# A change to a kernel

A Trainium2 kernel in raw Bass. Each change is traced through the code before it is run; then its result is given, and at the end why.

## The inputs

From the reference program:

~~~python
kernel_name = 'mk_adj_preln_d2_adj_r2_2acc98'
~~~

The reference program's inputs, by name, type and shape:

~~~text
x: float32 [32, 256, 128]
adj: float32 [256, 256]
L0_gnn_Wg0: float32 [128, 128]
L0_gnn_bg0: float32 [128]
L0_gnn_Wg1: float32 [128, 128]
L0_gnn_bg1: float32 [128]
L0_gnn_Wih: float32 [4, 512, 128]
L0_gnn_Whh: float32 [4, 512, 128]
L0_gnn_bih: float32 [4, 512]
L0_gnn_bhh: float32 [4, 512]
L1_gnn_Wc: float32 [128, 128]
L1_gnn_bc: float32 [128]
L1_gnn_g1: float32 [128]
L1_gnn_be1: float32 [128]
L1_gnn_Wq: float32 [128, 128]
L1_gnn_Wk: float32 [128, 128]
L1_gnn_Wv: float32 [128, 128]
L1_gnn_Wo: float32 [128, 128]
L1_gnn_bo: float32 [128]
L1_gnn_g2: float32 [128]
L1_gnn_be2: float32 [128]
L1_gnn_W1: float32 [128, 256]
L1_gnn_b1: float32 [256]
L1_gnn_W2: float32 [256, 128]
L1_gnn_b2: float32 [128]
L1_gnn_g3: float32 [128]
L1_gnn_be3: float32 [128]
~~~

## The kernel

This version passes the check below. Parts that the changes do not touch are left out, as marked.

~~~python
from contextlib import ExitStack
import concourse.bass as bass
from concourse import mybir
# ... lines 4 to 9 stand in the diff
RMAX = bass.bass_isa.ReduceOp.max
P = 128
NB, T, D = 32, 256, 128
TILES = NB * T // P
UB = 2
UT = UB * T // P
UW = UB * T
UNITS = NB // UB
CHUNK = 8
EPS = 1e-5
SQUARINGS = 16
MAX_SKIP = 4
# ... lines 22 to 27 stand in the diff
LANES = 2
LSTM_TURNS = NB // (LANE_B * LANES)
def lane_steps():
    steps = []
    for p, nb in ((1, 2), (2, 4), (3, 4), (4, 8)):
        windows = T // p + (T // p) % 2
# ... lines 34 to 39 left out
    done = 0
# ... lines 41 to 48 left out
    def __init__(self, sem, per=1):
        self.sem, self.per = sem, per
    def start(self, engine):
        engine.sem_inc(self.sem, 2 * self.per)
    def done(self, unit, n=None):
        return unit * self.per + (2 * self.per + (self.per if n is None else n))
def build(nc, d, out):
    with ExitStack() as top:
        def sem(name):
            return top.enter_context(nc.semaphore(name))
        def count(name, per=1):
            return Count(sem(name), per)
        def sb(name, shape, dt=F32, ctx=top):
            return ctx.enter_context(nc.sbuf_tensor(name, shape, dt))
        ps = top.enter_context(nc.psum_tensor("ps", [P, 8, 512], F32))
# ... lines 64 to 68 left out
        ident = ident2[:, 0, 0:P]
# ... lines 70 to 84 left out
        BC, G1, BE1, BO, G2, BE2, B2, G3, BE3 = range(9)
# ... lines 86 to 93 left out
        def layernorm_stats(dve, act, base):
            if dve is not None:
                h = [bn[:, :, k] for k in range(6)]
                nc.vector.tensor_tensor(mean2[:], h[1], h[4], ALU.add)
                nc.vector.tensor_tensor(diff[:], h[1], h[4], ALU.subtract)
                nc.vector.tensor_tensor(m2[:], h[2], h[5], ALU.add).then_inc(stats, 1)
                dve.wait_ge(stats, base + 1)
                nc.vector.scalar_tensor_tensor(std[:], diff[:], 0.25, diff[:], ALU.mult, ALU.mult).then_inc(stats, 1)
                dve.wait_ge(stats, base + 2)
                nc.vector.scalar_tensor_tensor(var[:], m2[:], 1.0 / D, std[:], ALU.mult, ALU.add).then_inc(stats, 1)
                dve.wait_ge(stats, base + 3)
                nc.vector.tensor_scalar(var[:], var[:], EPS, None, ALU.add).then_inc(stats, 1)
                dve.wait_ge(stats, base + 5)
                nc.vector.reciprocal(rstd[:], std[:]).then_inc(stats, 1)
                dve.wait_ge(stats, base + 6)
                nc.vector.scalar_tensor_tensor(nmr[:], mean2[:], -0.5, rstd[:], ALU.mult, ALU.mult).then_inc(stats, 1)
            if act is not None:
# ... lines 111 to 123 stand in the diff
            nc.vector.scalar_tensor_tensor(mo[:, VAR, :], mo[:, SQ, :], 1.0 / D, mo[:, DIFF2, :], ALU.mult,
                                           ALU.add).then_inc(made.sem, 1)
        lstm_ctx = top.enter_context(ExitStack())
        Hhi = sb("Hhi", [P, NB, HS], F32R, lstm_ctx)
# ... lines 128 to 130 left out
        bias = sb("bias", [P, MAX_SKIP * 4], F32, lstm_ctx)
        with ExitStack() as ctx:
# ... lines 133 to 137 left out
            rowsum_b = sb("rowsum_b", [P, 2, T], F32, ctx)
            bias0 = sb("bias0", [P, UT, D], F32, ctx)
            S = sb("S", [P, 2, T], F32, ctx)
            M = sb("M", [P, 2, T], F32, ctx)
# ... lines 142 to 178 left out
            with nc.Block() as block:
# ... lines 180 to 195 left out
                def _(pool):
# ... lines 197 to 208 left out
                    for n, W in enumerate((WX, WH)):
                        hi, lo = (W[:, k, :, :].rearrange("p a b -> p (a b)") for k in range(2))
# ... lines 211 to 392 left out
        with ExitStack() as ctx:
# ... lines 394 to 412 left out
            with nc.Block() as block:
                @block.tensor
                def _(pe):
# ... lines 416 to 418 left out
                    def step(turn, L, n):
                        p, b0, nb, windows, t = STEPS[n]
                        N = width(n)
# ... lines 422 to 454 left out
                def _(act):
# ... lines 456 to 459 left out
                    dst = {I: "gi", F: "gf", G: "gg", O: "go"}
                    def step(turn, L, n):
                        p, b0, nb, windows, t = STEPS[n]
                        N = width(n)
                        act.wait_ge(cell_made[L].sem, cell_made[L].done(turn, n))
                        act.wait_ge(h_made[L].sem, h_made[L].done(turn, n))
                        for g in ((I, G, F, O) if t else (I, G, O)):
                            seen = recurrent(n + 1) if g == F else n + 1
                            act.wait_ge(gate_mm[L][g].sem, gate_mm[L][g].done(turn, seen))
                            a = nc.scalar.activation(buf[dst[g]][:, L, 0:N], ps[:, 4 * L + g, 0:N],
                                                     ACT.Tanh if g == G else ACT.Sigmoid,
                                                     bias=bias[:, 4 * (p - 1) + g:4 * (p - 1) + g + 1])
# ... lines 472 to 480 left out
                def _(dve):
# ... lines 482 to 484 left out
                    def step(turn, L, n):
                        p, b0, nb, windows, t = STEPS[n]
                        N = width(n)
# ... lines 488 to 501 left out
                        if t < p - 1:
                            h, hi, lo = v["h32"], hhi[:, L, 0:N], hlo[:, L, 0:N]
                        else:
                            h = v["h32"].rearrange("p (b w) -> p b w", b=nb)[:, :, 0:T // p]
                            hi, lo = (state(H, turn, L, n, t, T // p) for H in (Hhi, Hlo))
# ... lines 507 to 513 left out
        with ExitStack() as ctx:
# ... lines 515 to 518 left out
            with nc.Block() as block:
# ... lines 520 to 545 left out
                def _(pe):
                    h_turned.start(pe)
                    with pe.Fori(0, UNITS // 2) as g:
                        for s in range(2):
                            pe.wait_ge(sum_made.sem, sum_made.done(g, s + 1))
                            pe.wait_ge(x_added.sem, x_added.done(g - 1, s + 1))
                            for k in range(UT):
                                last = nc.tensor.transpose(
                                    ps[:, s, k * P:(k + 1) * P],
                                    h32[:, s, k // 2, (k % 2) * P:(k % 2 + 1) * P], ident)
                            last.then_inc(h_turned.sem, 1)
        lstm_ctx.close()
        X2 = sb("X2", [P, TILES, D])
        X2T = sb("X2T", [P, NB * T])
# ... lines 560 to 562 left out
        with ExitStack() as ctx:
            Wc, Wq, Wk, Wv, Wo = (sb(n, [P, D], F32, ctx) for n in ("Wc", "Wq", "Wk", "Wv", "Wo"))
            u = sb("u1", [P, 2, UT, D], F32, ctx)
            xpT = sb("xpT", [P, UW], F32, ctx)
            t1 = sb("t1", [P, UT, D], F32, ctx)
            z1 = sb("z1", [P, UT, D], F32, ctx)
            x1 = sb("x1", [P, UT, D], F32, ctx)
            x1b = sb("x1b", [P, 2, UT, D], F32, ctx)
            x1T = sb("x1T", [P, 2, UW], F32, ctx)
            bn1 = sb("bn1", [P, 2, UT, 6], F32, ctx)
# ... lines 573 to 584 stand in the diff
            y2 = sb("y2", [P, UT, D], F32, ctx)
            z2 = sb("z2", [P, UT, D], F32, ctx)
            x2 = sb("x2", [P, UT, D], F32, ctx)
            u1_made = count("u1_made")
            xp_mm = count("xp_mm")
            xp_out = count("xp_out")
# ... lines 591 to 597 stand in the diff
            x1_made = count("x1_made")
            x1b_made = count("x1b_made")
            x1T_mm = count("x1T_mm")
            x1T_out = count("x1T_out")
# ... lines 602 to 617 stand in the diff
            oT_mm = count("oT_mm")
# ... lines 619 to 625 stand in the diff
            att_loaded = sem("att_loaded")
            PS_T, PS_O, PS_G = 4, 6, 7
            def scores(s):
                return ps[:, 2 * (s % 2):2 * (s % 2) + 2, :].rearrange("p a (b c) -> p (a b) c", b=2)
            def head(j):
                return j // 2 + 2 * (j % 2)
            def walk(engine, body):
                body(0, 0, True, True)
                with engine.Fori(0, UNITS // 2 - 1) as g:
                    body(g * 2 + 1, 1, False, True)
                    body(g * 2 + 2, 0, False, True)
                body(UNITS - 1, 1, False, False)
            with nc.Block() as block:
                @block.sync
                def _(sp):
                    for W, n in ((Wc, "Wc"), (Wq, "Wq"), (Wk, "Wk"), (Wv, "Wv"), (Wo, "Wo")):
# ... lines 642 to 652 stand in the diff
                                                ALU.add).then_inc(ln_rstd[n].sem, 1)
# ... lines 654 to 683 stand in the diff
                        for k in range(UT):
                            tile = bass.ds(unit * UT + k, 1)
# ... lines 686 to 744 stand in the diff
                            last = nc.vector.bn_stats(bn1[:, n, k, :], src[:, k, :])
# ... lines 746 to 763 stand in the diff
                        moments(0, unit, t1)
                    def make_x1(unit, par):
                        dve.wait_ge(zb_made[0].sem, zb_made[0].done(unit))
                        dve.wait_ge(x1T_mm.sem, x1T_mm.done(unit - 1))
                        dve.wait_ge(x1b_made.sem, x1b_made.done(unit - 1))
                        nc.vector.scalar_tensor_tensor(x1[:].rearrange("p a b -> p (a b)"),
# ... lines 770 to 785 stand in the diff
                        nc.vector.reciprocal(rden[:].unsqueeze(2), acc[:, :, HD:HD + 1]).then_inc(rden_made.sem, 1)
                        dve.wait_ge(rden_made.sem, rden_made.done(unit, s + 1))
                        dve.wait_ge(oT_mm.sem, oT_mm.done(unit - 1))
                        nc.vector.tensor_tensor(o_sb[:, s, :].rearrange("p (h c) -> p h c", h=HEADS), acc[:, :, 0:HD],
                                                rden[:].unsqueeze(2).broadcast_to([P, HEADS, HD]),
                                                ALU.mult).then_inc(o_out.sem, 1)
# ... lines 792 to 850 stand in the diff
                        c.start(pe)
# ... lines 852 to 858 stand in the diff
                                                        LT[:, k, :], start=k == 0, stop=k == 1)
                        last.then_inc(xp_mm.sem, 1)
                    def conv(unit):
                        pe.wait_ge(xp_out.sem, xp_out.done(unit))
                        for k in range(UT):
                            last = nc.tensor.matmul(ps[:, PS_G, k * P:(k + 1) * P], xpT[:, k * P:(k + 1) * P], Wc[:],
                                                    start=True, stop=True)
                        last.then_inc(wc_mm.sem, 1)
                    def turn(src, unit, sem):
# ... lines 868 to 979 stand in the diff
        with ExitStack() as ctx:
            hid = sb("hid", [P, 2, 2, UW], F32, ctx)
            x2b = sb("x2b", [P, 2, UT, D], F32, ctx)
            y3 = sb("y3", [P, 2, UT, D], F32, ctx)
            z3 = sb("z3", [P, 2, UT, D], F32, ctx)
# ... lines 985 to 987 left out
            mo3 = sb("mo3", [P, 2, 6, UT], F32, ctx)
            ve3 = sb("ve3", [P, 2, UT], F32, ctx)
            rs3 = sb("rs3", [P, 2, UT], F32, ctx)
# ... lines 991 to 1002 left out
            with nc.Block() as block:
                @block.sync
                def _(sp):
                    for s in range(2):
                        stored[s].start(sp)
                    with sp.Fori(0, UNITS // 2) as g:
                        for s in range(2):
                            sp.wait_ge(res_made.sem, res_made.done(g, s + 1))
                            sp.dma_start(out[:, bass.ds(g * (2 * UT) + s * UT, UT), :],
                                         res[:, s, :, :]).then_inc(stored[s].sem, 16)
                    for s in range(2):
                        sp.wait_ge(stored[s].sem, stored[s].done(UNITS // 2 - 1))
# ... lines 1015 to 1036 left out
                def _(act):
                    gelu_made.start(act)
                    with act.Fori(0, UNITS // 2) as g:
                        for s in range(2):
                            act.wait_ge(m_mm.sem, m_mm.done(g - 1, s + 1))
                            for j in range(2):
                                act.wait_ge(hid_mm.sem, hid_mm.done(g, 2 * s + j + 1))
                                nc.scalar.activation(hid[:, s, j, :], ps[:, 2 * s + j, :], ACT.Gelu,
                                                     bias=cols[:, 1 + j:2 + j]).then_inc(gelu_made.sem, 1)
                @block.gpsimd
                def _(pool):
                    for c in (x2b_made, xr_made, rs3_made, zg3_made):
                        c.start(pool)
                    with pool.Fori(0, UNITS // 2) as g:
                        for s in range(2):
                            tiles = bass.ds(g * (2 * UT) + s * UT, UT)
                            pool.wait_ge(y3_out.sem, y3_out.done(g - 1, s + 1))
                            nc.gpsimd.tensor_tensor(x2b[:, s, :, :], X2[:, tiles, :], row(B2),
                                                    ALU.add).then_inc(x2b_made.sem, 1)
                            pool.wait_ge(res_made.sem, res_made.done(g - 1, s + 1))
                            nc.gpsimd.tensor_tensor(xr[:, s, :, :], X[:, tiles, :], row(BE3),
                                                    ALU.add).then_inc(xr_made.sem, 1)
                        for s in range(2):
                            pool.wait_ge(st3.sem, st3.done(g, 4 * s + 4))
                            nc.gpsimd.tensor_tensor(ve3[:, s, :], mo3[:, s, VAR, :], eps[:],
                                                    ALU.add).then_inc(rs3_made.sem, 1)
# ... lines 1063 to 1066 left out
                            nc.gpsimd.tensor_tensor(z3[:, s, :, :], z3[:, s, :, :], row(G3),
                                                    ALU.mult).then_inc(zg3_made.sem, 1)
                @block.vector
                def _(dve):
                    for c in (y3_out, st3, z3_made, res_made):
                        c.start(dve)
                    with dve.Fori(0, UNITS // 2) as g:
                        for s in range(2):
                            dve.wait_ge(m_mm.sem, m_mm.done(g, s + 1))
                            dve.wait_ge(x2b_made.sem, x2b_made.done(g, s + 1))
                            nc.vector.tensor_tensor(y3[:, s, :, :],
                                                    ps[:, 4 + s, :].rearrange("p (a b) -> p a b", a=UT),
                                                    x2b[:, s, :, :], ALU.add).then_inc(y3_out.sem, 1)
                            dve.wait_ge(y3_out.sem, y3_out.done(g, s + 1))
                            for k in range(UT):
                                last = nc.vector.bn_stats(bn3[:, s, k, :], y3[:, s, k, :])
                            last.then_inc(st3.sem, 1)
                            dve.wait_ge(st3.sem, st3.done(g, 4 * s + 1))
                            moments_of(dve, bn3[:, s, :, :], mo3[:, s, :, :], st3, g, 4 * s + 1)
# ... lines 1086 to 1093 stand in the diff
                            dve.wait_ge(xr_made.sem, xr_made.done(g, s + 1))
                            dve.wait_ge(stored[s].sem, stored[s].done(g - 1))
                            nc.vector.tensor_tensor(res[:, s, :, :], z3[:, s, :, :], xr[:, s, :, :],
                                                    ALU.add).then_inc(res_made.sem, 1)
def kernel(**inputs):
# ... lines 1099 to 1106 left out
    def lstm_bias(m):
        return m.reshape(MAX_SKIP * 4, D).T
# ... lines 1109 to 1130 left out
~~~

## The check

Each version is built for the chip and then run in the instruction-level simulator with its race detector on. The run must end, and the outputs must be finite and agree with the reference within bounds. A version can fail by a data race, a semaphore race, a deadlock, NaN or inf, wrong values, a read of memory that it has not written, or a refusal by the build. The simulator fills memory that was never written with NaN and refuses most reads of bytes that still belong to an earlier tile.

## Change 1, to the kernel above

~~~diff
--- before.py
+++ after.py
@@ -4,6 +4,7 @@
 F32 = mybir.dt.float32
 F32R = mybir.dt.float32r
 BF16 = mybir.dt.bfloat16
+F16 = mybir.dt.float16
 ALU = mybir.AluOpType
 ACT = mybir.ActivationFunctionType
 AX = mybir.AxisListType
@@ -22,6 +23,7 @@
 HS = T + 2
 HEADS, HD = 4, 32
 HID = 256
+SCALE = HD ** -0.5
 MASKED = -(2.0 ** 100)
 I, F, G, O = range(4)
 LANE_B = 8
@@ -111,13 +113,13 @@
                 act.wait_ge(stats, base + 4)
                 nc.scalar.activation(std[:], var[:], ACT.Sqrt).then_inc(stats, 1)
                 act.wait_ge(stats, base + 7)
-        MEAN, VAR, SUM, DIFF, SQ, DIFF2 = range(6)
+        NMEAN, VAR, SUM, DIFF, SQ, DIFF2 = range(6)
         def moments_of(dve, b, mo, made, unit, n):
             nc.vector.tensor_tensor(mo[:, SUM, :], b[:, :, 1], b[:, :, 4], ALU.add)
             nc.vector.tensor_tensor(mo[:, DIFF, :], b[:, :, 1], b[:, :, 4], ALU.subtract)
             nc.vector.tensor_tensor(mo[:, SQ, :], b[:, :, 2], b[:, :, 5], ALU.add).then_inc(made.sem, 1)
             dve.wait_ge(made.sem, made.done(unit, n + 1))
-            nc.vector.tensor_scalar(mo[:, MEAN, :], mo[:, SUM, :], 0.5, None, ALU.mult)
+            nc.vector.tensor_scalar(mo[:, NMEAN, :], mo[:, SUM, :], -0.5, None, ALU.mult)
             nc.vector.scalar_tensor_tensor(mo[:, DIFF2, :], mo[:, DIFF, :], 0.25, mo[:, DIFF, :], ALU.mult,
                                            ALU.mult).then_inc(made.sem, 1)
             dve.wait_ge(made.sem, made.done(unit, n + 2))
@@ -573,12 +575,14 @@
             mo1 = sb("mo1", [P, 2, 6, UT], F32, ctx)
             ve1 = sb("ve1", [P, 2, UT], F32, ctx)
             rs1 = sb("rs1", [P, 2, UT], F32, ctx)
-            qT = sb("qT", [P, UW], F32, ctx)
-            kT = sb("kT", [P, UW], F32, ctx)
-            V1 = sb("V1", [P, UT, HEADS, HD + 1], F32, ctx)
+            nm1 = sb("nm1", [P, 2, UT], F32, ctx)
+            q = [sb(f"q_{n}", [P, UW], F32R, ctx) for n in ("hi", "lo")]
+            k_ = [sb(f"k_{n}", [P, UW], F32R, ctx) for n in ("hi", "lo")]
+            V3 = sb("V3", [P, 2, 3, UT, HEADS, HD + 1], BF16, ctx)
+            vrest = sb("vrest", [P, UT, HEADS, HD], F32, ctx)
             negmax = sb("negmax", [P, 2, HEADS], F32, ctx)
             prob = sb("prob", [P, 2, HEADS, T], F32, ctx)
-            probT = sb("probT", [P, 2, 2 * HEADS, P], F32, ctx)
+            probT = sb("probT", [P, 2, 2, 2 * HEADS, P], F16, ctx)
             rden = sb("rden", [P, HEADS], F32, ctx)
             o_sb = sb("o_sb", [P, UT, D], F32, ctx)
             oT = sb("oT", [P, UW], F32, ctx)
@@ -591,7 +595,7 @@
             wc_mm = count("wc_mm")
             t1_out = count("t1_out")
             ln_stats = [count("ln1_stats", 4), count("ln2_stats", 4)]
-            ln_rstd = [count("ln1_rstd", 2), count("ln2_rstd", 2)]
+            ln_rstd = [count("ln1_rstd", 3), count("ln2_rstd", 3)]
             z_made = [count("z1_made"), count("z2_made")]
             zg_made = [count("zg1_made"), count("zg2_made")]
             zb_made = [count("zb1_made"), count("zb2_made")]
@@ -602,16 +606,21 @@
             q_mm = count("q_mm")
             k_mm = count("k_mm")
             v_mm = count("v_mm")
-            q_out = count("q_out")
-            k_out = count("k_out")
-            v_out = count("v_out")
+            q_hi = count("q_hi")
+            q_lo = count("q_lo")
+            k_hi = count("k_hi")
+            k_lo = count("k_lo")
+            v_1 = count("v_1")
+            v_rest = count("v_rest")
+            v_2 = count("v_2")
+            v_3 = count("v_3")
             s_half = count("s_half", UT)
             s_mm = count("s_mm", UT)
             max_made = count("max_made", UT)
             exp_made = count("exp_made", UT)
-            pT_mm = count("pT_mm", 2 * UT)
-            pT_act = count("pT_act", UT)
-            pT_dve = count("pT_dve", UT)
+            pT_mm = count("pT_mm", UT)
+            pT_hi = count("pT_hi", UT)
+            pT_lo = count("pT_lo", UT)
             o_mm = count("o_mm", UT)
             rden_made = count("rden_made", UT)
             o_out = count("o_out", UT)
@@ -619,7 +628,7 @@
             oT_out = count("oT_out")
             wo_mm = count("wo_mm")
             y2_out = count("y2_out")
-            x2_kept = count("x2_kept")
+            x2_kept = count("x2_kept", 16)
             x2T_mm = count("x2T_mm")
             x2T_out = count("x2T_out")
             v_ones = sem("v_ones")
@@ -642,11 +651,18 @@
                         sp.dma_start(W[:], d[n]).then_inc(att_loaded, 16)
                     sp.dma_start(W1[:], d["W1"]).then_inc(late_loaded, 16)
                     sp.dma_start(W2[:], d["W2"]).then_inc(late_loaded, 16)
+                    x2_kept.start(sp)
+                    with sp.Fori(0, UNITS) as unit:
+                        sp.wait_ge(zb_made[1].sem, zb_made[1].done(unit))
+                        sp.dma_start(X2[:, bass.ds(unit * UT, UT), :], x2[:]).then_inc(x2_kept.sem, 16)
+                    sp.wait_ge(x2_kept.sem, x2_kept.done(UNITS - 1))
                 @block.gpsimd
                 def _(pool):
-                    for c in (*ln_rstd, *zg_made, *zb_made, x1b_made):
+                    for c in (*ln_rstd, *zg_made, *zb_made, x1b_made, v_2, v_3):
                         c.start(pool)
-                    nc.gpsimd.memset(V1[:, :, :, HD:HD + 1], 1.0).then_inc(v_ones, 1)
+                    for par in range(2):
+                        for part in range(3):
+                            nc.gpsimd.memset(V3[:, par, part, :, :, HD:HD + 1], float(part == 0)).then_inc(v_ones, 1)
                     def norm(n, unit, z, gain, shift, dst):
                         pool.wait_ge(ln_stats[n].sem, ln_stats[n].done(unit))
                         nc.gpsimd.tensor_tensor(ve1[:, n, :], mo1[:, n, VAR, :], eps[:],
@@ -654,30 +670,44 @@
                         pool.wait_ge(ln_rstd[n].sem, ln_rstd[n].done(unit, 1))
                         nc.gpsimd.tensor_tensor(rs1[:, n, :], ve1[:, n, :], minus_half[:],
                                                 ALU.pow).then_inc(ln_rstd[n].sem, 1)
+                        pool.wait_ge(ln_rstd[n].sem, ln_rstd[n].done(unit, 2))
+                        nc.gpsimd.tensor_tensor(nm1[:, n, :], mo1[:, n, NMEAN, :], rs1[:, n, :],
+                                                ALU.mult).then_inc(ln_rstd[n].sem, 1)
                         pool.wait_ge(z_made[n].sem, z_made[n].done(unit))
                         nc.gpsimd.tensor_tensor(z[:], z[:], row(gain), ALU.mult).then_inc(zg_made[n].sem, 1)
                         pool.wait_ge(zg_made[n].sem, zg_made[n].done(unit))
                         nc.gpsimd.tensor_tensor(dst[:], z[:], row(shift), ALU.add).then_inc(zb_made[n].sem, 1)
-                    def front(unit, par):
-                        norm(0, unit, z1, G1, BE1, z1)
+                    def keep_x1(unit, par):
                         pool.wait_ge(x1_made.sem, x1_made.done(unit))
                         pool.wait_ge(y2_out.sem, y2_out.done(unit - 2))
                         nc.gpsimd.tensor_tensor(x1b[:, par, :, :], x1[:], row(BO), ALU.add).then_inc(x1b_made.sem, 1)
+                    def split_v(unit, par):
+                        parts = [V3[:, par, n, :, :, 0:HD].rearrange("p a h c -> p (a h) c") for n in range(3)]
+                        rest = vrest[:].rearrange("p a h c -> p (a h) c")
+                        pool.wait_ge(v_rest.sem, v_rest.done(unit))
+                        nc.gpsimd.tensor_copy(parts[1], rest).then_inc(v_2.sem, 1)
+                        pool.wait_ge(v_2.sem, v_2.done(unit))
+                        nc.gpsimd.tensor_tensor(parts[2], rest, parts[1], ALU.subtract).then_inc(v_3.sem, 1)
                     def back(unit):
                         pool.wait_ge(x2T_mm.sem, x2T_mm.done(unit - 1))
                         pool.wait_ge(x2_kept.sem, x2_kept.done(unit - 1))
                         norm(1, unit, z2, G2, BE2, x2)
                     def body(unit, par, first, more):
+                        if more:
+                            norm(0, unit + 1, z1, G1, BE1, z1)
+                            keep_x1(unit + 1, 1 - par)
                         if not first:
                             back(unit - 1)
                         if more:
-                            front(unit + 1, 1 - par)
-                    front(0, 0)
+                            split_v(unit + 1, 1 - par)
+                    norm(0, 0, z1, G1, BE1, z1)
+                    keep_x1(0, 0)
+                    split_v(0, 0)
                     walk(pool, body)
                     back(UNITS - 1)
                 @block.scalar
                 def _(act):
-                    for c in (u1_made, x1T_out, q_out, exp_made, pT_act, oT_out, x2T_out):
+                    for c in (u1_made, xp_out, *z_made, x1T_out, q_hi, k_hi, v_1, exp_made, pT_hi, oT_out, x2T_out):
                         c.start(act)
                     def make_u(unit, par):
                         act.wait_ge(x1_made.sem, x1_made.done(unit - 2))
@@ -686,59 +716,90 @@
                             last = nc.scalar.activation(u[:, par, k, :], X[:, tile, :].rearrange("p a b -> p (a b)"),
                                                         ACT.Relu, bias=nmr[:, tile], scale=rstd[:, tile])
                         last.then_inc(u1_made.sem, 1)
+                    def take(unit, mm, dst, out):
+                        act.wait_ge(mm.sem, mm.done(unit))
+                        nc.scalar.activation(dst, ps[:, PS_G, :], ACT.Copy).then_inc(out.sem, 1)
+                    def xp(unit):
+                        act.wait_ge(wc_mm.sem, wc_mm.done(unit - 1))
+                        take(unit, xp_mm, xpT[:], xp_out)
                     def turn_x1(unit, par):
-                        act.wait_ge(x1T_mm.sem, x1T_mm.done(unit))
                         act.wait_ge(v_mm.sem, v_mm.done(unit - 2))
-                        nc.scalar.activation(x1T[:, par, :], ps[:, PS_G, :], ACT.Copy).then_inc(x1T_out.sem, 1)
+                        take(unit, x1T_mm, x1T[:, par, :], x1T_out)
                     def turn_o(unit):
-                        act.wait_ge(oT_mm.sem, oT_mm.done(unit))
                         act.wait_ge(wo_mm.sem, wo_mm.done(unit - 1))
-                        nc.scalar.activation(oT[:], ps[:, PS_G, :], ACT.Copy).then_inc(oT_out.sem, 1)
+                        take(unit, oT_mm, oT[:], oT_out)
                     def turn_x2(unit):
-                        act.wait_ge(x2T_mm.sem, x2T_mm.done(unit))
-                        nc.scalar.activation(X2T[:, bass.ds(unit * UW, UW)], ps[:, PS_G, :],
-                                             ACT.Copy).then_inc(x2T_out.sem, 1)
+                        take(unit, x2T_mm, X2T[:, bass.ds(unit * UW, UW)], x2T_out)
+                    def normalise(n, unit, src, z):
+                        act.wait_ge(ln_rstd[n].sem, ln_rstd[n].done(unit))
+                        act.wait_ge((x1_made if n == 0 else zb_made[1]).sem,
+                                    (x1_made if n == 0 else zb_made[1]).done(unit - 1))
+                        for k in range(UT):
+                            last = nc.scalar.activation(z[:, k, :], src[:, k, :], ACT.Identity,
+                                                        bias=nm1[:, n, k:k + 1], scale=rs1[:, n, k:k + 1])
+                        last.then_inc(z_made[n].sem, 1)
+                    def qkv(unit, par):
+                        act.wait_ge(q_mm.sem, q_mm.done(unit))
+                        nc.scalar.activation(q[0][:], ps[:, 0, :], ACT.Copy, scale=SCALE).then_inc(q_hi.sem, 1)
+                        act.wait_ge(k_mm.sem, k_mm.done(unit))
+                        nc.scalar.activation(k_[0][:], ps[:, 1, :], ACT.Copy).then_inc(k_hi.sem, 1)
+                        act.wait_ge(v_mm.sem, v_mm.done(unit))
+                        act.wait_ge(o_mm.sem, o_mm.done(unit - 2))
+                        nc.scalar.activation(V3[:, par, 0, :, :, 0:HD].rearrange("p a h c -> p (a h) c"),
+                                             ps[:, PS_G, :].rearrange("p (a c) -> p a c", c=HD),
+                                             ACT.Copy).then_inc(v_1.sem, 1)
                     def exps(unit, s):
                         act.wait_ge(max_made.sem, max_made.done(unit, s + 1))
-                        act.wait_ge(pT_mm.sem, pT_mm.done(unit, 2 * (s - 1)))
+                        act.wait_ge(pT_mm.sem, pT_mm.done(unit, s - 1))
                         for h in range(HEADS):
                             last = nc.scalar.activation(prob[:, s % 2, h, :], scores(s)[:, h, :], ACT.Exp,
                                                         bias=negmax[:, s % 2, h:h + 1])
                         last.then_inc(exp_made.sem, 1)
                     def turn_p(unit, s):
-                        act.wait_ge(pT_mm.sem, pT_mm.done(unit, 2 * s + 1))
+                        act.wait_ge(pT_mm.sem, pT_mm.done(unit, s + 1))
                         act.wait_ge(o_mm.sem, o_mm.done(unit, s - 1))
-                        nc.scalar.activation(probT[:, s % 2, 0:HEADS, :].rearrange("p a b -> p (a b)"), ps[:, PS_T, :],
-                                             ACT.Copy).then_inc(pT_act.sem, 1)
+                        nc.scalar.activation(probT[:, s % 2, 0, :, :].rearrange("p a b -> p (a b)"),
+                                             ps[:, PS_T:PS_T + 2, :].rearrange("p a b -> p (a b)"),
+                                             ACT.Copy).then_inc(pT_hi.sem, 1)
                     def body(unit, par, first, more):
-                        act.wait_ge(q_mm.sem, q_mm.done(unit))
-                        act.wait_ge(s_mm.sem, s_mm.done(unit - 1))
-                        nc.scalar.activation(qT[:], ps[:, 0, :], ACT.Copy, scale=HD ** -0.5).then_inc(q_out.sem, 1)
                         if more:
                             make_u(unit + 1, 1 - par)
-                        exps(unit, 0)
+                        exps(unit, 1)
+                        if more:
+                            xp(unit + 1)
+                        turn_p(unit, 0)
+                        exps(unit, 2)
                         if not first:
                             turn_o(unit - 1)
-                        exps(unit, 1)
-                        turn_p(unit, 0)
-                        exps(unit, 2)
                         turn_p(unit, 1)
+                        if more:
+                            normalise(0, unit + 1, t1, z1)
                         exps(unit, 3)
                         turn_p(unit, 2)
                         if more:
                             turn_x1(unit + 1, 1 - par)
+                            qkv(unit + 1, 1 - par)
                         turn_p(unit, 3)
+                        if not first:
+                            normalise(1, unit - 1, y2, z2)
+                        if more:
+                            exps(unit + 1, 0)
                         if not first:
                             turn_x2(unit - 1)
                     make_u(0, 0)
+                    xp(0)
+                    normalise(0, 0, t1, z1)
                     turn_x1(0, 0)
+                    qkv(0, 0)
+                    exps(0, 0)
                     walk(act, body)
                     turn_o(UNITS - 1)
+                    normalise(1, UNITS - 1, y2, z2)
                     turn_x2(UNITS - 1)
                 @block.vector
                 def _(dve):
-                    for c in (xp_out, t1_out, *ln_stats, *z_made, x1_made, k_out, v_out, max_made, pT_dve, rden_made,
-                              o_out, y2_out, x2_kept):
+                    for c in (t1_out, *ln_stats, x1_made, q_lo, k_lo, v_rest, max_made, pT_lo, rden_made, o_out,
+                              y2_out):
                         c.start(dve)
                     def moments(n, unit, src):
                         for k in range(UT):
@@ -746,18 +807,9 @@
                         last.then_inc(ln_stats[n].sem, 1)
                         dve.wait_ge(ln_stats[n].sem, ln_stats[n].done(unit, 1))
                         moments_of(dve, bn1[:, n, :, :], mo1[:, n, :, :], ln_stats[n], unit, 1)
-                    def normalise(n, unit, src, z):
-                        dve.wait_ge(ln_rstd[n].sem, ln_rstd[n].done(unit))
-                        for k in range(UT):
-                            last = nc.vector.tensor_scalar(z[:, k, :], src[:, k, :], mo1[:, n, MEAN, k:k + 1],
-                                                           rs1[:, n, k:k + 1], ALU.subtract, ALU.mult)
-                        last.then_inc(z_made[n].sem, 1)
-                    def xp(unit):
-                        dve.wait_ge(xp_mm.sem, xp_mm.done(unit))
-                        dve.wait_ge(wc_mm.sem, wc_mm.done(unit - 1))
-                        nc.vector.tensor_copy(xpT[:], ps[:, PS_G, :]).then_inc(xp_out.sem, 1)
                     def conv(unit):
                         dve.wait_ge(wc_mm.sem, wc_mm.done(unit))
+                        dve.wait_ge(z_made[0].sem, z_made[0].done(unit - 1))
                         nc.vector.tensor_tensor(t1[:], ps[:, PS_G, :].rearrange("p (a b) -> p a b", a=UT), row(BC),
                                                 ALU.add).then_inc(t1_out.sem, 1)
                         dve.wait_ge(t1_out.sem, t1_out.done(unit))
@@ -770,16 +822,29 @@
                                                        z1[:].rearrange("p a b -> p (a b)"), 0.0,
                                                        u[:, par, :, :].rearrange("p a b -> p (a b)"),
                                                        ALU.max, ALU.add).then_inc(x1_made.sem, 1)
+                    def qkv(unit, par):
+                        dve.wait_ge(q_hi.sem, q_hi.done(unit))
+                        nc.vector.scalar_tensor_tensor(q[1][:], ps[:, 0, :], SCALE, q[0][:].bitcast(F32), ALU.mult,
+                                                       ALU.subtract).then_inc(q_lo.sem, 1)
+                        dve.wait_ge(k_hi.sem, k_hi.done(unit))
+                        nc.vector.tensor_tensor(k_[1][:], ps[:, 1, :], k_[0][:].bitcast(F32),
+                                                ALU.subtract).then_inc(k_lo.sem, 1)
+                        dve.wait_ge(v_1.sem, v_1.done(unit))
+                        dve.wait_ge(v_3.sem, v_3.done(unit - 1))
+                        nc.vector.tensor_tensor(vrest[:].rearrange("p a h c -> p (a h) c"),
+                                                ps[:, PS_G, :].rearrange("p (a c) -> p a c", c=HD),
+                                                V3[:, par, 0, :, :, 0:HD].rearrange("p a h c -> p (a h) c"),
+                                                ALU.subtract).then_inc(v_rest.sem, 1)
                     def row_max(unit, s):
                         dve.wait_ge(s_mm.sem, s_mm.done(unit, s + 1))
                         dve.wait_ge(exp_made.sem, exp_made.done(unit, s - 1))
                         nc.vector.tensor_reduce(negmax[:, s % 2, :], scores(s), AX.X, ALU.max,
                                                 negate=True).then_inc(max_made.sem, 1)
                     def turn_p(unit, s):
-                        dve.wait_ge(pT_mm.sem, pT_mm.done(unit, 2 * s + 2))
-                        dve.wait_ge(o_mm.sem, o_mm.done(unit, s - 1))
-                        nc.vector.tensor_copy(probT[:, s % 2, HEADS:, :].rearrange("p a b -> p (a b)"),
-                                              ps[:, PS_T + 1, :]).then_inc(pT_dve.sem, 1)
+                        dve.wait_ge(pT_hi.sem, pT_hi.done(unit, s + 1))
+                        hi, lo = (probT[:, s % 2, n, :, :].rearrange("p a b -> p (a b)") for n in range(2))
+                        nc.vector.tensor_tensor(lo, ps[:, PS_T:PS_T + 2, :].rearrange("p a b -> p (a b)"), hi,
+                                                ALU.subtract).then_inc(pT_lo.sem, 1)
                     def make_o(unit, s):
                         dve.wait_ge(o_mm.sem, o_mm.done(unit, s + 1))
                         acc = ps[:, PS_O, 0:HEADS * (HD + 1)].rearrange("p (h c) -> p h c", h=HEADS)
@@ -792,59 +857,42 @@
                     def add_o(unit, par):
                         dve.wait_ge(wo_mm.sem, wo_mm.done(unit))
                         dve.wait_ge(x1b_made.sem, x1b_made.done(unit))
+                        dve.wait_ge(z_made[1].sem, z_made[1].done(unit - 1))
                         nc.vector.tensor_tensor(y2[:], ps[:, PS_O, :].rearrange("p (a b) -> p a b", a=UT),
                                                 x1b[:, par, :, :], ALU.add).then_inc(y2_out.sem, 1)
                         dve.wait_ge(y2_out.sem, y2_out.done(unit))
                         moments(1, unit, y2)
-                    def keep_x2(unit):
-                        dve.wait_ge(zb_made[1].sem, zb_made[1].done(unit))
-                        nc.vector.tensor_copy(X2[:, bass.ds(unit * UT, UT), :], x2[:]).then_inc(x2_kept.sem, 1)
                     def body(unit, par, first, more):
-                        dve.wait_ge(k_mm.sem, k_mm.done(unit))
-                        dve.wait_ge(s_mm.sem, s_mm.done(unit - 1))
-                        nc.vector.tensor_copy(kT[:], ps[:, 1, :]).then_inc(k_out.sem, 1)
-                        dve.wait_ge(v_mm.sem, v_mm.done(unit))
-                        dve.wait_ge(o_mm.sem, o_mm.done(unit - 1))
-                        for k in range(UT):
-                            last = nc.vector.tensor_copy(
-                                V1[:, k, :, 0:HD],
-                                ps[:, 2, k * D:(k + 1) * D].rearrange("p (h c) -> p h c", h=HEADS))
-                        last.then_inc(v_out.sem, 1)
-                        row_max(unit, 0)
                         row_max(unit, 1)
+                        turn_p(unit, 0)
+                        if not first:
+                            make_o(unit - 1, 3)
+                        if more:
+                            conv(unit + 1)
+                        row_max(unit, 2)
+                        turn_p(unit, 1)
+                        make_o(unit, 0)
                         if not first:
                             add_o(unit - 1, 1 - par)
-                        turn_p(unit, 0)
-                        if more:
-                            xp(unit + 1)
-                        row_max(unit, 2)
-                        make_o(unit, 0)
-                        turn_p(unit, 1)
-                        if not first:
-                            normalise(1, unit - 1, y2, z2)
-                        if more:
-                            conv(unit + 1)
                         row_max(unit, 3)
+                        turn_p(unit, 2)
+                        if more:
+                            make_x1(unit + 1, 1 - par)
                         make_o(unit, 1)
                         if more:
-                            normalise(0, unit + 1, t1, z1)
-                        turn_p(unit, 2)
-                        if more:
-                            make_x1(unit + 1, 1 - par)
-                        if not first:
-                            keep_x2(unit - 1)
+                            qkv(unit + 1, 1 - par)
+                        turn_p(unit, 3)
                         make_o(unit, 2)
-                        turn_p(unit, 3)
-                        make_o(unit, 3)
-                    xp(0)
+                        if more:
+                            row_max(unit + 1, 0)
                     conv(0)
-                    normalise(0, 0, t1, z1)
                     make_x1(0, 0)
-                    dve.wait_ge(v_ones, 1)
+                    dve.wait_ge(v_ones, 6)
+                    qkv(0, 0)
+                    row_max(0, 0)
                     walk(dve, body)
+                    make_o(UNITS - 1, 3)
                     add_o(UNITS - 1, 1)
-                    normalise(1, UNITS - 1, y2, z2)
-                    keep_x2(UNITS - 1)
                 @block.tensor
                 def _(pe):
                     for c in (s_half, xp_mm, wc_mm, x1T_mm, q_mm, k_mm, v_mm, s_mm, pT_mm, o_mm, oT_mm, wo_mm, x2T_mm):
@@ -852,7 +900,8 @@
                     pe.wait_ge(att_loaded, 80)
                     def xp(unit, par):
                         pe.wait_ge(u1_made.sem, u1_made.done(unit))
-                        pe.wait_ge(oT_out.sem, oT_out.done(unit - 2))
+                        pe.wait_ge(x2T_out.sem, x2T_out.done(unit - 3))
+                        pe.wait_ge(v_rest.sem, v_rest.done(unit - 1))
                         for b in range(UB):
                             for k in range(2):
                                 last = nc.tensor.matmul(ps[:, PS_G, b * T:(b + 1) * T], u[:, par, 2 * b + k, :],
@@ -868,112 +917,120 @@
                         for k in range(UT):
                             last = nc.tensor.transpose(ps[:, PS_G, k * P:(k + 1) * P], src[:, k, :], ident)
                         last.then_inc(sem, 1)
-                    def turn_x1(unit):
-                        pe.wait_ge(x1_made.sem, x1_made.done(unit))
-                        turn(x1, unit, x1T_mm.sem)
                     def turn_o(unit):
                         pe.wait_ge(o_out.sem, o_out.done(unit))
                         pe.wait_ge(x2T_out.sem, x2T_out.done(unit - 1))
-                        pe.wait_ge(x1T_out.sem, x1T_out.done(unit))
                         turn(o_sb, unit, oT_mm.sem)
+                    def turn_x1(unit):
+                        pe.wait_ge(x1_made.sem, x1_made.done(unit))
+                        pe.wait_ge(oT_out.sem, oT_out.done(unit - 2))
+                        turn(x1, unit, x1T_mm.sem)
+                    def turn_x2(unit):
+                        pe.wait_ge(zb_made[1].sem, zb_made[1].done(unit))
+                        turn(x2, unit, x2T_mm.sem)
                     def out_proj(unit):
                         pe.wait_ge(oT_out.sem, oT_out.done(unit))
                         for k in range(UT):
                             last = nc.tensor.matmul(ps[:, PS_O, k * P:(k + 1) * P], oT[:, k * P:(k + 1) * P], Wo[:],
                                                     start=True, stop=True)
                         last.then_inc(wo_mm.sem, 1)
-                    def turn_x2(unit):
-                        pe.wait_ge(zb_made[1].sem, zb_made[1].done(unit))
-                        turn(x2, unit, x2T_mm.sem)
                     def qkv(unit, par):
                         pe.wait_ge(x1T_out.sem, x1T_out.done(unit))
-                        pe.wait_ge(exp_made.sem, exp_made.done(unit - 1))
+                        pe.wait_ge(exp_made.sem, exp_made.done(unit - 1, 3))
                         nc.tensor.matmul(ps[:, 0, :], Wq[:], x1T[:, par, :], start=True, stop=True)\
                             .then_inc(q_mm.sem, 1)
                         nc.tensor.matmul(ps[:, 1, :], Wk[:], x1T[:, par, :], start=True, stop=True)\
                             .then_inc(k_mm.sem, 1)
                         for k in range(UT):
-                            last = nc.tensor.matmul(ps[:, 2, k * P:(k + 1) * P], x1T[:, par, k * P:(k + 1) * P], Wv[:],
-                                                    start=True, stop=True)
+                            last = nc.tensor.matmul(ps[:, PS_G, k * P:(k + 1) * P], x1T[:, par, k * P:(k + 1) * P],
+                                                    Wv[:], start=True, stop=True)
                         last.then_inc(v_mm.sem, 1)
                     def score(unit, s):
                         if s == 0:
-                            pe.wait_ge(q_out.sem, q_out.done(unit))
-                            pe.wait_ge(k_out.sem, k_out.done(unit))
-                        if s == 1:
-                            pe.wait_ge(v_out.sem, v_out.done(unit))
+                            pe.wait_ge(q_lo.sem, q_lo.done(unit))
+                            pe.wait_ge(k_lo.sem, k_lo.done(unit))
                         pe.wait_ge(exp_made.sem, exp_made.done(unit, s - 1))
                         b, qt = divmod(s, 2)
                         for half in range(2):
                             for bank in range(2):
                                 nc.tensor.matmul(scores(s)[:, 2 * bank + half, :], identb[:], maskb[:, qt, :],
                                                  start=True, stop=False)
-                            for bank in range(2):
-                                j = 2 * bank + half
-                                rows_h = slice(head(j) * HD, (head(j) + 1) * HD)
-                                last = nc.tensor.matmul(scores(s)[:, j, :], qT[rows_h, s * P:(s + 1) * P],
-                                                        kT[rows_h, b * T:(b + 1) * T], start=False, stop=True)
+                            for n, (a, c) in enumerate(((0, 0), (0, 1), (1, 0))):
+                                for bank in range(2):
+                                    j = 2 * bank + half
+                                    rows_h = slice(head(j) * HD, (head(j) + 1) * HD)
+                                    last = nc.tensor.matmul(scores(s)[:, j, :], q[a][rows_h, s * P:(s + 1) * P],
+                                                            k_[c][rows_h, b * T:(b + 1) * T], start=False,
+                                                            stop=n == 2)
                             if half == 0:
                                 last.then_inc(s_half.sem, 1)
                                 pe.wait_ge(s_half.sem, s_half.done(unit, s + 1))
                         last.then_inc(s_mm.sem, 1)
                     def turn_p(unit, s):
                         pe.wait_ge(exp_made.sem, exp_made.done(unit, s + 1))
-                        pe.wait_ge(pT_act.sem, pT_act.done(unit, s))
-                        pe.wait_ge(pT_dve.sem, pT_dve.done(unit, s))
-                        for h in range(HEADS):
+                        pe.wait_ge(pT_lo.sem, pT_lo.done(unit, s))
+                        for j in range(HEADS):
                             for k in range(2):
-                                at = (h % 2 * 2 + k) * P
-                                last = nc.tensor.transpose(ps[:, PS_T + h // 2, at:at + P],
-                                                           prob[:, s % 2, h, k * P:(k + 1) * P], ident)
-                            if h % 2:
-                                last.then_inc(pT_mm.sem, 1)
-                    def weigh_v(unit, s):
-                        pe.wait_ge(pT_act.sem, pT_act.done(unit, s + 1))
-                        pe.wait_ge(pT_dve.sem, pT_dve.done(unit, s + 1))
+                                at = (j % 2 * 2 + k) * P
+                                last = nc.tensor.transpose(ps[:, PS_T + j // 2, at:at + P],
+                                                           prob[:, s % 2, j, k * P:(k + 1) * P], ident)
+                        last.then_inc(pT_mm.sem, 1)
+                    def weigh_v(unit, par, s):
+                        pe.wait_ge(pT_lo.sem, pT_lo.done(unit, s + 1))
                         pe.wait_ge(o_out.sem, o_out.done(unit, s))
                         if s == 0:
+                            pe.wait_ge(v_3.sem, v_3.done(unit))
+                        if s == 1:
                             pe.wait_ge(y2_out.sem, y2_out.done(unit - 1))
                         for j in range(HEADS):
                             h = head(j)
                             for k in range(2):
-                                last = nc.tensor.matmul(ps[:, PS_O, h * (HD + 1):(h + 1) * (HD + 1)],
-                                                        probT[:, s % 2, 2 * j + k, :], V1[:, s // 2 * 2 + k, h, :],
-                                                        start=k == 0, stop=k == 1)
+                                for n, (a, c) in enumerate(((0, 0), (0, 1), (0, 2), (1, 0), (1, 1))):
+                                    last = nc.tensor.matmul(ps[:, PS_O, h * (HD + 1):(h + 1) * (HD + 1)],
+                                                            probT[:, s % 2, a, 2 * j + k, :],
+                                                            V3[:, par, c, s // 2 * 2 + k, h, :],
+                                                            start=k + n == 0, stop=(k, n) == (1, 4))
                         last.then_inc(o_mm.sem, 1)
                     def body(unit, par, first, more):
-                        qkv(unit, par)
-                        score(unit, 0)
+                        score(unit, 1)
+                        if more:
+                            xp(unit + 1, 1 - par)
+                        turn_p(unit, 0)
+                        if not first:
+                            weigh_v(unit - 1, 1 - par, 3)
+                        if more:
+                            conv(unit + 1)
+                        score(unit, 2)
+                        if more:
+                            pe.wait_ge(t1_out.sem, t1_out.done(unit + 1))
                         if not first:
                             turn_o(unit - 1)
-                        score(unit, 1)
+                        turn_p(unit, 1)
+                        weigh_v(unit, par, 0)
                         if not first:
                             out_proj(unit - 1)
-                        turn_p(unit, 0)
-                        if more:
-                            xp(unit + 1, 1 - par)
-                        score(unit, 2)
-                        weigh_v(unit, 0)
-                        turn_p(unit, 1)
-                        if more:
-                            conv(unit + 1)
                         score(unit, 3)
-                        weigh_v(unit, 1)
                         turn_p(unit, 2)
-                        weigh_v(unit, 2)
                         if more:
                             turn_x1(unit + 1)
+                        weigh_v(unit, par, 1)
+                        if more:
+                            qkv(unit + 1, 1 - par)
                         turn_p(unit, 3)
+                        weigh_v(unit, par, 2)
+                        if more:
+                            score(unit + 1, 0)
+                            pe.wait_ge(v_rest.sem, v_rest.done(unit + 1))
                         if not first:
-                            if more:
-                                pe.wait_ge(x1T_out.sem, x1T_out.done(unit + 1))
                             turn_x2(unit - 1)
-                        weigh_v(unit, 3)
                     xp(0, 0)
                     conv(0)
                     pe.wait_ge(t1_out.sem, t1_out.done(0))
                     turn_x1(0)
+                    qkv(0, 0)
+                    score(0, 0)
                     walk(pe, body)
+                    weigh_v(UNITS - 1, 1, 3)
                     turn_o(UNITS - 1)
                     out_proj(UNITS - 1)
                     turn_x2(UNITS - 1)
@@ -1086,8 +1143,8 @@
                         for s in range(2):
                             dve.wait_ge(rs3_made.sem, rs3_made.done(g, 2 * s + 2))
                             for k in range(UT):
-                                last = nc.vector.tensor_scalar(z3[:, s, k, :], y3[:, s, k, :], mo3[:, s, MEAN, k:k + 1],
-                                                               rs3[:, s, k:k + 1], ALU.subtract, ALU.mult)
+                                last = nc.vector.tensor_scalar(z3[:, s, k, :], y3[:, s, k, :], mo3[:, s, NMEAN, k:k + 1],
+                                                               rs3[:, s, k:k + 1], ALU.add, ALU.mult)
                             last.then_inc(z3_made.sem, 1)
                         for s in range(2):
                             dve.wait_ge(zg3_made.sem, zg3_made.done(g, s + 1))
~~~

### Trace

1. Inventory, in diff order.
- New names `F16` and `SCALE`; `MEAN` becomes `NMEAN` with factor -0.5.
- Buffers: `nm1` is added; `q`, `k_` become hi/lo F32R pairs; `V3` (bf16, two parities, three parts), `vrest`, and fp16 `probT` hi/lo appear.
- Counters: `ln_rstd` per 3, `x2_kept` per 16, `pT_mm` per UT; `q_hi/q_lo/k_hi/k_lo/v_1/v_rest/v_2/v_3/pT_hi/pT_lo` are new.
- SP takes over the X2 copy by DMA.
- Pool computes `nm1`, splits V and reorders `body`.
- ACT gains `xp`, `normalise`, `qkv` and a two-bank `turn_p`.
- DVE gets the low parts and a new order.
- PE moves V to bank 7 and rotates the order: `weigh_v(unit - 1, ..., 3)` goes to the next unit, and `out_proj` moves.
- The last hunk adds NMEAN instead of subtracting MEAN.

2. Counter arithmetic. `done(u, n)` is `u*per + 2*per + n`, and `start` gives `2*per`. For `ln_rstd`, per 3, unit 0 starts at 6; the three pool increments give 7, 8, 9, while `done(0,1)`=7, `done(0,2)`=8, `done(0)`=9. `x2_kept` starts at 32 and the first DMA brings 48 = `done(0)`. Can two X2 DMAs share the semaphore in flight? DMA u waits `zb_made[1].done(u)`, and Pool's `back(u)` waits `x2_kept.done(u - 1)` first, so only one is in flight. The counts agree.

3. Layer norm. Can `mo1`, `rs1`, `nm1` be overwritten while ACT or Pool still reads them? DVE `conv(u)` waits `z_made[0].done(u - 1)` before writing t1 and later mo1; `add_o` waits `z_made[1].done(u - 1)`. Pool waited `z_made[n]` of the previous unit within the previous `norm`. `nm1` is -mean*rstd, so Identity with scale rstd and that bias gives (x-mean)*rstd. The last hunk's add of NMEAN matches. z1 is rewritten only after `x1_made.done(u - 1)`, z2 after `zb_made[1].done(u - 1)`. For z2 the DMA reads x2, not z2, so that wait is sufficient.

4. Q, K, V splits. ACT writes the hi part, and DVE waits `q_hi`, `k_hi`, `v_1` before reading the same PSUM bank, so the two engines do not meet in a bank. The Trainium skill's PSUM page calls such meetings collisions even for two reads; these waits order them. Are q and k_ still read by `score(u, 3)` when unit u+1 is written? PE issues `score(u, 3)` before `qkv(u + 1)`, and the TensorE page states that matmuls complete in program order, so `q_mm` covers it. V3 parity: ACT waits `o_mm.done(u - 2)`; Pool's parts follow `v_rest`; `weigh_v` waits `v_3` at s=0. The ones columns (six memsets) are awaited by `v_ones, 6` before `qkv(0, 0)` on DVE, hence before `v_rest` and `v_3`. All bytes are written first.

5. Scores, prob, probT. `score(u+1, 0)` into banks 0-1 follows `q_lo` and `k_lo`; bank 0-1's old scores were released by `exp_made.done(u, 3)` in `qkv`. `score(u+1, 1)` waits `exp_made.done(u+1, 0)`, that is `exps(u, 3)`. `turn_p` on PE waits `pT_lo.done(u, s)`, which follows `pT_hi`. ACT's probT write waits `o_mm.done(u, s - 1)`, the matching parity. Closed.

6. Bank 7 (`PS_G`) in body(1): `xp(2)` waits `x2T_out.done(-1)` and `v_rest.done(1)`; `conv(2)` waits `xp_out`; `turn_o(0)` follows the wait on `t1_out.done(2)`; `turn_x1(2)` waits `oT_out.done(0)`; V of `qkv(2)` follows `x1T_out.done(2)`; `turn_x2(0)` follows `v_rest.done(2)`. In the last body, turn_o follows `x2T_out.done` of the earlier unit, and turn_x2 follows out_proj's `oT_out` wait. Every reader is released before the next writer.

7. Bank 6 (`PS_O`). Writers are `weigh_v` (columns 0 to 131) and `out_proj` (columns 0 to 511, `ps[:, PS_O, k * P:(k + 1) * P]` for k=0..3). Readers are DVE `make_o` and `add_o`. PE order in body(1): `weigh_v(0, 0, 3)`, then `turn_o(0)`, `turn_p(1, 1)`, `weigh_v(1, 1, 0)`, `out_proj(0)`, `score(1, 3)`, `turn_p(1, 2)`, `weigh_v(1, 1, 1)`.
- `weigh_v(1, 1, 0)` waits `o_out.done(1, 0)`, so `make_o(0, 3)` has finished.
- `weigh_v(1, 1, 1)` waits `y2_out.done(0)`, so `add_o(0)` has finished.
- Between them, does `out_proj(0)` wait for `make_o(1, 0)` to read what `weigh_v(1, 1, 0)` just wrote? Its only wait is `pe.wait_ge(oT_out.sem, oT_out.done(unit))` with unit 0.

8. Is that wait enough by a chain? `oT_out.done(0)` comes from ACT `turn_o(0)`, which waits `wo_mm.done(-1)` and `oT_mm.done(0)`; the transpose waited `o_out.done(0)`, that is unit 0's four outputs only. ACT issues it after `exps(1, 2)`, before its `turn_p(1, 1)`. None of these needs `o_out.done(1, 1)`. PE's own later waits before this point, `exp_made.done(1, 2)`, `pT_lo.done(1, 1)`, `o_out.done(1, 0)` and `v_3.done(1)`, are met by ACT `exps(1, 1)`, DVE `turn_p(1, 0)` and `make_o(0, 3)`, and Pool. DVE issues `row_max(1, 2)`, `turn_p(1, 1)`, then `make_o(1, 0)`, so the latter comes after all of them. `make_o(1, 0)` itself starts on `o_mm.done(1, 1)`, given by the last matmul right before out_proj. Thus the DVE `reciprocal` and `tensor_tensor` reads of bank 6, all partitions, are unordered with out_proj's writes to the same columns, and either may come first. The removed order had out_proj before `weigh_v(unit, 0)`, with `y2_out` awaited at s=0; that protection is gone. The overlap recurs in every body from unit 1 to 15; body(0) skips it by `first`.

9. Remaining places. Deadlock: `add_o(0)` waits `wo_mm`, whose chain passes `exps(1, 2)` and `row_max(1, 2)`, issued earlier on DVE; Pool's `back(u - 1)` needs ACT's normalise after `turn_p(u, 3)`, which does not need `v_3(u + 1)`. No cycle appears. Operands: Pool touches only SBUF; PSUM outputs keep 4-byte types; the fp16 by bf16 matmul is a pairing on which the Trainium skill does not say. The SBUF total cannot be formed from the printed lines; growth is about 10 KiB.

10. Weighing. The unordered bank 6 access in step 7 is present on every schedule from the second unit. If the overwrite came first, values would also be wrong, but the race detector should meet the unordered accesses first. A build refusal over the mixed 16-bit operands or space is the smaller alternative. Forecast: a data race between `out_proj(unit - 1)` and `make_o(unit, 0)`.

Verdict before the run: it fails with a data race (chance of passing: 5 in 100).

### Result

The version failed with a data race.

~~~text
PsumBankConflict: PSUM bank conflict (core 0): DVE READ(ps) and the earlier PE WRITE(ps) both use PSUM bank 6, partitions 0-31, and nothing orders them: the earlier instruction is PE instruction #1959 and engine DVE is only synchronized with PE instructions through #1955.
Prior Instruction I-4670 :  PE Matmult out=[dt.float32@ps_set+3456:[[4096, 128], [1, 128]]] in=[dt.float32@Wo_set:[[128, 128], [1, 128]], dt.float32@oT_set+384:[[512, 128], [1, 128]]] start_tensor_calc=True stop_tensor_calc=True tile_size=(128, 128) tile_position=(0, 0)  update:S[wo_mm]++1
Current Instruction I-3893 : DVE Reciprocal wait:S[o_mm]>=R[DVE_tmp_3841] out=[dt.float32@rden_set:[[4, 128], [1, 4]]] in=[dt.float32@ps_set+3104:[[4096, 128], [33, 4]]]  update:S[rden_made]++1
~~~

## Trying a fix

Step 7 found it, and step 8 its missing order. The PE Matmult I-4670 with `Wo` is `out_proj(unit - 1)`; DVE Reciprocal I-3893 is `make_o(unit, 0)`, both in bank 6. PE must wait for `o_out.done(unit, 1)` between `weigh_v(unit, par, 0)` and `out_proj(unit - 1)`.

~~~diff
--- before.py
+++ after.py
@@ -1009,4 +1009,5 @@
                         weigh_v(unit, par, 0)
                         if not first:
+                            pe.wait_ge(o_out.sem, o_out.done(unit, 1))
                             out_proj(unit - 1)
                         score(unit, 3)
~~~

The new wait orders both bank 6 reads of `make_o(unit, 0)` before the projection. DVE issues that call before `add_o(unit - 1)`, and it needs only matmuls PE has already issued, so no cycle arises. The wait stands in `body`, so the last `out_proj(UNITS - 1)` asks for no count beyond the end; `turn_o` covers it. Risk: a second race, or values out of bounds from the fp16 and bf16 splits, hidden so far. Chance of passing: 88 in 100.

The patched version passed the check.

The run confirms that `pe.wait_ge(o_out.sem, o_out.done(unit, 1))` closes the race and that the check finds no second fault behind it; the patched version was not run on a chip. It cures the fault: `o_out` is raised by the later of the two reads. The overlap of `out_proj(unit - 1)` with `make_o(unit, 0)` is given up. Putting `out_proj(unit - 1)` back before `weigh_v(unit, par, 0)`, with `y2_out` awaited at s=0, would not do alone: DVE issues `make_o(unit, 0)` before `add_o(unit - 1)`, so that call would wait for `weigh_v(unit, par, 0)` while PE waited for `add_o(unit - 1)`, a deadlock. `add_o(unit - 1)` would have to move before `make_o(unit, 0)` as well; this was not run.

## Why change 1 failed

The rule is the PSUM page's in the Trainium skill: a TensorE write and a VectorE read may not meet in one bank and quadrant unguarded. The order has to come from the code.

In the earlier kernel `out_proj(unit - 1)` came before `weigh_v(unit, 0)`, which waited `y2_out.done(unit - 1)` at s=0.

On a chip the result could be wrong too (not run): the page measures such pairs, where they overlap in time, raising `PSUM_COLLISION`, with mostly wrong data read.

The trace in hindsight. The forecast was right, by the real cause, and steps 7 and 8 decided it: the message shows exactly the pair they name. Recounted: body 1 to body 15 do contain it, and the growth is 10400 bytes per partition, so "about 10 KiB" holds. The doubt in step 9 over fp16 by bf16 operands and over space is settled for the build and the simulator: the patched version keeps those operands and all the buffers, and it passed. Step 9 left the space total to unprinted lines and said so.

To carry over. When matmul groups that share a PSUM bank are reordered, check for each new neighbour that the later writer waits, directly or through a chain, for the reader of the earlier group's result; a wait on its own input's readiness covers that reader only if the chain behind it passes through the reader or through a later compute instruction or drain of the reader's engine.
